# A change to a kernel

A Trainium2 kernel in raw Bass. Each change is traced through the code before it is run; then its result is given, and at the end why.

## The inputs

From the reference program:

~~~python
kernel_name = 'mk_conv_preact_d1_conv_nhwc768_r2_8650c2'
_drawn_inputs = setup_inputs
def setup_inputs(seed: int=0):
    np.random.seed(seed)
    _w = jnp.asarray
    def _rec_inputs():
        import jax
        import jax.numpy as jnp
        _gk = jax.random.key(seed)
        x = -0.0002221 + 1 * jax.random.normal(jax.random.fold_in(_gk, 1), (8, 32, 32, 384), jnp.float32)
        return x
    x = _rec_inputs()
    def _L0_conv_setup():
        import jax, jax.numpy as jnp
        import numpy as np
        DIM = 384
        NUM_BLOCKS = 4
        BLOCK = DIM // NUM_BLOCKS
        SCALE = 0.02
        def _block_mul(t, w):
            return jnp.einsum('...bd,bdk->...bk', t, w)
        key = jax.random.key(seed)
        ks = jax.random.split(key, 7)
        x = jax.random.normal(ks[0], (8, 32, 32, DIM), dtype=jnp.float32)
        w1 = SCALE * jax.random.normal(ks[1], (2, NUM_BLOCKS, BLOCK, BLOCK), dtype=jnp.float32)
        b1 = SCALE * jax.random.normal(ks[2], (2, NUM_BLOCKS, BLOCK), dtype=jnp.float32)
        w2 = SCALE * jax.random.normal(ks[3], (2, NUM_BLOCKS, BLOCK, BLOCK), dtype=jnp.float32)
        b2 = SCALE * jax.random.normal(ks[4], (2, NUM_BLOCKS, BLOCK), dtype=jnp.float32)
        lim = 1.0 / np.sqrt(DIM)
        bias_w = jax.random.uniform(ks[5], (DIM, DIM), minval=-lim, maxval=lim, dtype=jnp.float32)
        bias_b = jax.random.uniform(ks[6], (DIM,), minval=-lim, maxval=lim, dtype=jnp.float32)
        return {'x': x, 'w1': w1, 'b1': b1, 'w2': w2, 'b2': b2, 'bias_w': bias_w, 'bias_b': bias_b}
    _L0_conv_all = _L0_conv_setup()
    _L0_conv_in = {k: v for k, v in _L0_conv_all.items() if k in ('w1', 'b1', 'w2', 'b2', 'bias_w', 'bias_b')}
    del _L0_conv_all
    return {'x': x, 'L0_conv_w1': _L0_conv_in['w1'], 'L0_conv_b1': _L0_conv_in['b1'], 'L0_conv_w2': _L0_conv_in['w2'], 'L0_conv_b2': _L0_conv_in['b2'], 'L0_conv_bias_w': _L0_conv_in['bias_w'], 'L0_conv_bias_b': _L0_conv_in['bias_b']}
def setup_inputs(seed=0):
    import zlib
    import numpy as np
    out = dict(_drawn_inputs(seed))
    spreads = {}
    factors = {'L0_conv_b1': 8.0}
    for name, (base, spread) in spreads.items():
        noise = np.random.default_rng([zlib.crc32(name.encode()), seed]).standard_normal(out[name].shape)
        drawn = base * np.exp(spread * noise) if base else spread * noise
        out[name] = jnp.asarray(drawn.astype(out[name].dtype))
    for name, factor in factors.items():
        out[name] = (out[name] * factor).astype(out[name].dtype)
    return out
~~~

## The kernel

This version passes the check below. Parts that the changes do not touch are left out, as marked.

~~~python
import numpy as np
import concourse.bass as bass
from concourse import mybir
from contextlib import ExitStack
BATCHES, SIDE, CH = 8, 32, 384
BLOCKS, BC = 4, 96
GROUP = 12
TILES = 8
NT = 3
KT = NT + 1
# ... lines 11 to 16 stand in the diff
    for kind in range(2):
        for j in range(2):
            first = kind == 0 and j == 0
            for kw in range(17):
                c = np.cos(2 * np.pi * kw * w / SIDE) / ROOT
                s = -np.sin(2 * np.pi * kw * w / SIDE) / ROOT
                t = width[kind, 2 * j:2 * j + 2]
                half = np.sqrt(0.5)
# ... lines 25 to 44 left out
    height = np.zeros((SIDE, 16, 2))
    height[:, 0, 0] = 1
    height[:, 0, 1] = (-1.0) ** kh
    for q in range(1, 16):
        height[:, q, 0] = np.sqrt(2) * np.cos(2 * np.pi * kh * q / SIDE)
        height[:, q, 1] = np.sqrt(2) * np.sin(2 * np.pi * kh * q / SIDE)
    height /= ROOT
    hgt = np.zeros((2, TILES, 2, 2, 4, 4, SIDE))
    rows = height.reshape(SIDE, TILES, 2, 2)
# ... lines 54 to 59 stand in the diff
    xib = np.zeros_like(xia)
    for t in range(TILES):
        for j in range(2):
            q = 2 * t + j
            for x in range(2):
                for part in range(2):
                    xf[part, 0, t, j, x, part, x] = height[:, q, 0]
                    xia[part, x, :, part, t, j, x] = height[:, q, 0]
                    if q == 0:
                        xf[part, 1, t, j, x, part, x] = height[:, 0, 1]
                        xi[part, x, :, part, 64 + x] = height[:, 0, 1]
# ... lines 71 to 90 stand in the diff
    block3 = np.zeros((128, 128))
    for a in range(128):
        for b in range(128):
# ... lines 94 to 99 left out
H_SCALE = 32.0
Z_EVAC = 2.0 ** -7
H_EVAC = 1 / H_SCALE
G_EVAC = 2.0 ** -12
W_TOP = 8.0
TAB, TAB16 = {}, {}
TABW = TAB16W = 0
# ... lines 107 to 113 stand in the diff
    width, hgt, xf, xi, inv, const = fourier_tables()
    own, block3 = group_tables()
    tab = np.zeros((128, TABW))
    tab16 = np.zeros((128, TAB16W))
    def put(name, a):
        table, place = (tab, TAB) if name in TAB else (tab16, TAB16)
        table[:a.shape[0], place[name][0]:place[name][1]] = a.reshape(a.shape[0], -1)
# ... lines 121 to 125 left out
    inv = H_SCALE * inv.transpose(1, 0, 2)
# ... lines 127 to 136 left out
    mark_a = mark.copy()
    mark_a[1, 0, 0, 0, 15] = 1
    mark_a[2, :, :, 0, 15] = 1
    mark_a[2, 0, 0, 0, 15] = 0
# ... lines 141 to 148 stand in the diff
    return tab, np.stack([high, low], axis=1), marks.astype(np.float16)
def spectral_block_kernel(nc, x, w1, b1, b1h, w2, w2t, b2, bias_wt, bias_b, tab_d, tab16_d, marks_d, out):
    f32 = mybir.dt.float32
    f16 = mybir.dt.float16
# ... lines 153 to 155 left out
    AX = mybir.AxisListType
    ctx = ExitStack()
    with ctx:
        def sb(name, shape, dt=f32):
            return ctx.enter_context(nc.sbuf_tensor(name, shape, dt))
        def sem(name):
            return ctx.enter_context(nc.semaphore(name))
        x_sb = [sb(f"x_sb{p}", [128, TILES, CH]) for p in range(2)]
        yraw = sb("yraw", [128, NT, 2, 512])
        y = [sb(f"y{p}", [128, 2, KT, 2, 512], f16) for p in range(2)]
# ... lines 166 to 172 stand in the diff
        tab = sb("tab", [128, TABW])
        tab16 = sb("tab16", [128, 2, TAB16W], f16)
        w1R = sb("w1R", [128, 2, BLOCKS, 2, BC], f16)
        w1I = sb("w1I", [128, 2, BLOCKS, 2, BC], f16)
# ... lines 177 to 186 stand in the diff
        qv = sb("qv", [128, NT + 1])
        var = sb("var", [128, NT])
# ... lines 189 to 195 stand in the diff
        peaks2 = sb("peaks2", [128, 3])
        power = sb("power", [128, 2])
        s1 = sb("s1", [128, 1])
# ... lines 199 to 214 left out
        w2T = view(g_words, 1536, BC, BLOCKS, 2, BC + 3)
        banks = [ctx.enter_context(nc.psum_tensor(f"bank{i}", [128, 512], f32)) for i in range(8)]
        y_bank = banks[0:2]
        b_bank = banks[2:5]
        c_bank = banks[5:8]
        def rho_bank(j, more):
# ... lines 221 to 230 stand in the diff
        width_in = sem("width_in")
        consts_in = sem("consts_in")
# ... lines 233 to 256 left out
        y_raw = sem("y_raw")
        y_sq = sem("y_sq")
# ... lines 259 to 264 left out
        z_prod, zh_ready, zl_ready = sem("z_prod"), sem("zh_ready"), sem("zl_ready")
        spec_prod = sem("spec_prod")
# ... lines 267 to 280 stand in the diff
            return tab16[0:rows, :, TAB16[name][0]:TAB16[name][1]]
        width = T("width").rearrange("k (a m) -> k a m", a=2)
# ... lines 283 to 289 stand in the diff
        rowscale = T("rowscale")
        coef = T("coef")
        def w1_loads():
            for q in range(3):
                for ri in range(2):
                    yield w1raw[q:128:4, 0:3, ri, :], w1[ri, 0:3].rearrange("b (i q) n -> q i b n", q=3)[q]
# ... lines 296 to 301 left out
        def w2_loads():
# ... lines 303 to 307 left out
            for row in range(2):
                yield w2raw[BC + 1 + row:BC + 2 + row, :, 0, :], bias_b.rearrange("(o b n) -> o b n", o=1, b=BLOCKS)
            for blk in range(BLOCKS):
                yield w2T[:, blk, 0, BC:BC + 1], b2[0, blk, :].rearrange("(n o) -> n o", o=1)
        def bias_loads():
            for q in range(3):
                yield biasraw[q:128:4, :, :], bias_wt[0:288, :].rearrange("(b i q) n -> q i b n", q=3, b=3)[q]
# ... lines 315 to 339 stand in the diff
                    w2f[0:BC + 3].rearrange("k b a n -> k (b a n)"), w2scale[0:BC + 3, :])
        block = ctx.enter_context(nc.Block())
        @block.sync
        def _(sp):
            def load(b, p):
                for h in range(2):
                    sp.dma_start(x_sb[p][:, 4 * h:4 * h + 4, :].rearrange("p t c -> p (t c)"),
                                 x[b, :, h * 4 * CH:(h + 1) * 4 * CH]).then_inc(x_loaded[p][h], 16)
# ... lines 348 to 351 left out
            for dst, src in w1_loads():
                sp.dma_start(dst, src).then_inc(w1_in, 16)
            sp.dma_start(tab[:, WIDTH_COLS:TABW], tab_d[:, WIDTH_COLS:TABW]).then_inc(consts_in, 16)
            sp.wait_ge(zeroed, N_ZERO)
            with nc.allow_non_contiguous_dma(reason="one column of 96 per block"):
                for dst, src in w2_loads():
                    sp.dma_start(dst, src).then_inc(w2_in, 16)
            for dst, src in bias_loads():
                sp.dma_start(dst, src).then_inc(bias_in, 16)
            sp.dma_start(tab16[:, :, :], tab16_d).then_inc(tables_in, 16)
            for dst, src in b1_loads():
                sp.dma_start(dst, src).then_inc(b1_in, 16)
            load(1, 1)
            for dst, src in mark_loads():
                sp.dma_start(dst, src).then_inc(marks_in, 16)
# ... lines 367 to 386 left out
            for h in range(2):
                sp.wait_ge(stored[h], 16 * BATCHES + 16 * TILES // 2)
        @block.tensor
        def _(pe):
            def mm(o, lhsT, rhs, start, stop, **kw):
                return nc.tensor.matmul(o, lhsT, rhs, start=start, stop=stop, **kw)
            def p1(b, p, m, first=False):
                h, ct = m // NT, m % NT
                if m >= 2 or not first:
                    pe.wait_ge(y_raw, Y_ITEMS * b + m - 1)
                if m == 0 and not first:
                    pe.wait_ge(dve_step, NSTEP * (b - 1) + VAR_READ)
# ... lines 399 to 402 left out
                for i in range(4):
                    t = 4 * h + i
                    src = x_sb[p][:, t, 128 * ct:128 * ct + 128]
                    last = mm(y_bank[m % 2][:, 128 * i:128 * i + 128], src, width[:, 0 if t == 0 else 1, :], True, True)
                last.then_inc(y_prod, 1)
# ... lines 408 to 410 left out
            def mean(b):
                pe.wait_ge(y_raw, Y_ITEMS * (b + 1))
                pe.wait_ge(dve_step, NSTEP * b + MEANS)
                group_mean(mc, 0).then_inc(mean_prod, 1)
            def variance(b):
                pe.wait_ge(dve_step, NSTEP * b + MOMENTS)
                group_mean(qv, 8).then_inc(var_prod, 1)
            def mm3(o, S, W, start, stop, **kw):
                mm(o, S[0], W[0], start, False, **kw)
                mm(o, S[0], W[1], False, False, **kw)
                return mm(o, S[1], W[0], False, stop, **kw)
            def c1(b, p, first):
# ... lines 423 to 427 left out
                for u in range(9):
# ... lines 429 to 437 left out
                    bank = b_bank[u % 3]
                    if u < 8:
                        half, t = u // 4, u % 4
                        for k in range(2):
                            blk = 2 * half + k
# ... lines 443 to 472 stand in the diff
                pe.wait_ge(zl_ready, 9 * b + u + 1)
                rows = BC if u in SHORT_UNITS else 128
                table = xf if u == 8 else height[:, :, int(u in SHORT_UNITS), :]
                mm3(c_bank[u % 3][0:rows, 0:CH], [table[:, s, 0:rows] for s in range(2)],
                    [z[:, s, u, :] for s in range(2)], True, True).then_inc(spec_prod, 1)
            def p4(b, p, more, first):
                for j in range(10):
                    if j == 4:
                        c2_bias(b, p, 0 if more else 2, more, first)
                    if j == 3 and more:
                        pe.wait_ge(y_raw, Y_ITEMS * (b + 2))
# ... lines 484 to 488 left out
                    elif j > 4:
                        pe.wait_ge(rhoh_ready, 10 * b + j - 4)
                        pe.wait_ge(rhol_ready, 10 * b + j - 4)
# ... lines 492 to 494 left out
                    bank = rho_bank(j, more)
                    if j < 8:
                        K = BC if j in SHORT_UNITS else 128
                        for c in range(4):
                            last = mm3(bank[0:BC, 128 * c:128 * c + 128], [r[0:K, s, j, BC * c:BC * c + BC] for s in range(2)],
                                       [heightT[0:K, s, int(j in SHORT_UNITS), :] for s in range(2)], True, True)
                    else:
                        for c in range(2):
                            blk = 2 * (j - 8) + c
                            last = mm3(bank[0:BC, 132 * c:132 * c + 132], [r[:, s, 8, BC * blk:BC * blk + BC] for s in range(2)],
                                       [xi[:, s, :] for s in range(2)], True, True)
                    last.then_inc(rho_prod, 1)
# ... lines 507 to 547 stand in the diff
            def image(b, p, more=True, first=False):
                c1(b, p, first)
# ... lines 550 to 560 left out
                pe.wait_ge(rhoh_ready, 10 * b + 10)
                pe.wait_ge(rhol_ready, 10 * b + 10)
# ... lines 563 to 570 stand in the diff
                    if gi == 1 and more:
                        mean(b + 1)
                    if gi == 3 and more:
                        variance(b + 1)
                p6(b, range(EARLY, TILES))
# ... lines 576 to 582 left out
            for k in range(2):
                for blk in range(BLOCKS):
                    M = BC + 3 if k == 0 else BC
                    last = mm(c_bank[k][0:M, 96 * blk:96 * blk + 96], w2T[:, blk, k, 0:M], w2raw[0:BC, blk, 1, :], True, True)
                last.then_inc(w2_prod, 1)
# ... lines 588 to 593 left out
        def _(pool):
# ... lines 595 to 599 left out
            def all_peak(own, over_all):
                nc.gpsimd.partition_all_reduce(over_all, own, 128, bass.bass_isa.ReduceOp.max).then_inc(peak_reduced, 1)
# ... lines 602 to 618 left out
            (high, rest), src, scale = w2_parts
            do(nc.gpsimd.tensor_scalar(src, src, scale, None, ALU.mult))
            do(nc.gpsimd.tensor_copy(high, src))
            nc.gpsimd.tensor_tensor(rest, src, high, ALU.subtract).then_inc(w2_ready, 1)
        @block.scalar
        def _(act):
# ... lines 625 to 639 stand in the diff
            def y_high(b, p, ct):
                act.wait_ge(dve_step, NSTEP * b + CENTRED)
# ... lines 642 to 659 stand in the diff
                    nc.scalar.activation(z[:, 0, u, :], b_bank[u % 3][:, 0:CH], ACT.Copy, scale=Z_EVAC).then_inc(zh_ready, 1)
                r_high(b, 0)
                for m in range(8):
                    if more and m < Y_ITEMS:
                        y_copy(b + 1, m)
                    r_high(b, m + 1)
                    if first and m == 1:
# ... lines 667 to 686 stand in the diff
                g_high(b, 0, more)
                if more:
# ... lines 689 to 694 left out
                for gi in range(4, 7):
                    if more:
                        y_high(b + 1, 1 - p, gi - 4)
# ... lines 698 to 704 stand in the diff
                square(0, ct)
            std(0)
            for s in range(2):
                act.wait_ge(w1r_ready, s + 1)
                nc.scalar.activation(w1I[:, s, :, 1, :], w1R[:, s, :, 0, :], ACT.Copy).then_inc(w1i_ready, 1)
                nc.scalar.activation(w1I[:, s, :, 0, :], w1R[:, s, :, 1, :], ACT.Copy, scale=-1.0).then_inc(w1i_ready, 1)
# ... lines 711 to 718 left out
        def _(dve):
            def stat(b, k):
                dve.wait_ge(dve_step, NSTEP * b + k)
# ... lines 722 to 779 stand in the diff
                flat = "k a m -> k (a m)"
                low(y[p][:, 1, ct, :, :].rearrange(flat), yraw[:, ct, :, :].rearrange(flat), rstd[:, ct:ct + 1],
                    y[p][:, 0, ct, :, :].rearrange(flat)).then_inc(yl_ready, 1)
            def spectrum_sum(b, u):
                rows = BC if u in SHORT_UNITS else 128
                dve.wait_ge(spec_prod, 9 * b + u + 1)
                nc.vector.scalar_tensor_tensor(out=rsum[0:rows, u, :], in0=c_bank[u % 3][0:rows, 0:CH], scalar=H_EVAC,
                                               in1=b1s[0:rows, u // 4, :], op0=ALU.mult, op1=ALU.add).then_inc(spec_sum, 1)
            def r_low(b, u):
                rows = BC if u in SHORT_UNITS else 128
                dve.wait_ge(spec_sum, 9 * b + u + 1)
# ... lines 791 to 806 stand in the diff
                    dve.wait_ge(stored[t // 4], 16 * b + 16)
                nc.vector.scalar_tensor_tensor(out=o_sb[:, t, :], in0=o_bank[t % 4][:, 0:CH], scalar=unscale[:, :], in1=x_sb[p][:, t, :],
                                               op0=ALU.mult, op1=ALU.add).then_inc(o_ready, 1)
            def image(b, p, more=True, first=False):
                for u in range(9):
                    dve.wait_ge(z_prod, 9 * b + u + 1)
                    dve.wait_ge(zh_ready, 9 * b + u + 1)
                    low(z[:, 1, u, :], b_bank[u % 3][:, 0:CH], Z_EVAC, z[:, 0, u, :]).then_inc(zl_ready, 1)
# ... lines 815 to 821 left out
                for u in range(1, 9):
                    spectrum_sum(b, u)
                    r_low(b, u - 1)
                    if first and u == 3:
# ... lines 826 to 846 stand in the diff
                if more:
                    moments(b + 1)
# ... lines 849 to 859 left out
                g_low(b, 7, more)
                for t in range(EARLY, TILES):
# ... lines 862 to 871 stand in the diff
            def do(ins):
                steps[0] += 1
# ... lines 874 to 883 left out
            def first_scale():
# ... lines 885 to 889 left out
                nc.vector.tensor_tensor(extreme[:, 0:2], extreme[:, 0:2], coef[:, 0:2], ALU.mult).then_inc(peak_ready, 1)
# ... lines 891 to 895 left out
            def weight_low(dst, src, scale, ready):
                dve.wait_ge(ready, 1)
                low(dst[1], src, scale, dst[0]).then_inc(ready, 1)
            def second_forms():
# ... lines 900 to 905 left out
                nc.vector.tensor_tensor(w2f[0:BC, :, 3, :], w2raw[0:BC, :, 0, :], v_bank[0:BC], ALU.subtract).then_inc(w2_forms, 1)
                nc.vector.tensor_scalar(w2f[BC:BC + 3, :, 2, :], w2raw[BC:BC + 3, :, 1, :], rowscale[BC:BC + 3, :], None, ALU.mult).then_inc(w2_forms, 1)
            def largest_weight():
                dve.wait_ge(w2_forms, 2)
                nc.vector.tensor_reduce(extreme[0:BC + 3, 2:3], w2f[0:BC + 3, :, :, :], AX.XYZ, ALU.max, apply_absolute_value=True).then_inc(second_largest, 1)
            def largest_bias():
                dve.wait_ge(bias_in, 16 * N_BIAS)
                nc.vector.tensor_reduce(extreme[:, 3:4], biasraw[:, :, :], AX.XY, ALU.max, apply_absolute_value=True).then_inc(second_largest, 1)
            def second_scales():
# ... lines 915 to 920 left out
                nc.vector.tensor_scalar(unscale[:, :], unscale[:, :], 1 / (G_EVAC * H_SCALE), None, ALU.mult).then_inc(s2_ready, 1)
# ... lines 922 to 924 left out
            nc.vector.tensor_scalar(w1_high, w1_src, w1_scale, None, ALU.mult).then_inc(w1r_ready, 1)
# ... lines 926 to 938 left out
    return np.array([[h for q in (2 * t, 2 * t + 1) for h in ((0, SIDE // 2) if q == 0 else (q, SIDE - q))] for t in range(TILES)])
def kernel(x, L0_conv_w1, L0_conv_b1, L0_conv_w2, L0_conv_b2, L0_conv_bias_w, L0_conv_bias_b):
    import concourse.bacc as bacc
    from concourse.bass_utils import run_bass_kernel_spmd
    rows = rows_of_tiles()
# ... lines 944 to 948 left out
    tab, tab16, marks = constants()
# ... lines 950 to 962 left out
    got = run_bass_kernel_spmd(nc, [arrays], core_ids=[0]).results[0]["out_0"]
    got = got.reshape(BATCHES, 4, SIDE, TILES, CH).transpose(0, 3, 1, 2, 4)
# ... lines 965 to 969 left out
~~~

## The check

Each version is built for the chip and then run in the instruction-level simulator with its race detector on. The run must end, and the outputs must be finite and agree with the reference within bounds. A version can fail by a data race, a semaphore race, a deadlock, NaN or inf, wrong values, a read of memory that it has not written, or a refusal by the build. The simulator fills memory that was never written with NaN and refuses most reads of bytes that still belong to an earlier tile.

## Change 1, to the kernel above

~~~diff
--- before.py
+++ after.py
@@ -11,6 +11,9 @@
 PIX = SIDE * SIDE
 GN_EPS = 1e-5
 ROOT = float(np.sqrt(SIDE))
+def by_unit(a):
+    a = np.moveaxis(a, -3, -1)
+    return np.stack([a[..., 0, :, :, :], np.roll(a[..., 1, :, :, :], 1, axis=-3)], axis=-4)
 def fourier_tables():
     w = np.arange(SIDE)
     width = np.zeros((2, 4, SIDE, 2, 2, 2, 16))
@@ -54,6 +57,7 @@
     for slot in range(4):
         for kind in range(2 if slot < 3 else 1):
             hgt[kind, :, :, :, slot, slot] = rows.transpose(1, 2, 3, 0)
+    hgt = hgt.transpose(0, 4, 2, 3, 1, 5, 6)
     xf = np.zeros((2, 2, TILES, 2, 2, 2, 2, SIDE))
     xi = np.zeros((2, 2, SIDE, 2, 66))
     xia = np.zeros((2, 2, SIDE, 2, TILES, 2, 2))
@@ -71,20 +75,19 @@
                     else:
                         xf[part, 1, t, j, x, 1 - part, x] = height[:, q, 1] * (1 if part == 0 else -1)
                         xib[part, x, :, part, t, j, x] = height[:, q, 1]
-    xi[..., 0:32] = xia.reshape(2, 2, SIDE, 2, 32)
-    xi[..., 32:64] = xib.reshape(2, 2, SIDE, 2, 32)
+    xi[..., 0:32] = np.moveaxis(xib, 4, 6).reshape(2, 2, SIDE, 2, 32)
+    xi[..., 32:64] = np.moveaxis(xia, 4, 6).reshape(2, 2, SIDE, 2, 32)
+    xf = np.moveaxis(xf, 2, 4)
     back = width.copy()
     back[..., 0:15] *= 2
-    width = width.reshape(2, 128, 2, 64)
-    back = back.reshape(2, 128, 2, 64)
-    inv = np.zeros((3, 128, 128))
-    for n, (kind, odd) in enumerate(((0, 0), (1, 0), (1, 1))):
-        r, i = back[kind, :, 0].T, back[kind, :, 1].T
-        inv[n] = np.concatenate([i, r] if odd else [r, i])
     const = np.zeros((2, TILES, 2, 2))
     for t in range(TILES):
-        got = width[0 if t == 0 else 1].sum(0).reshape(2, 2, 2, 16)[..., 15]
+        got = width[0 if t == 0 else 1].reshape(128, 2, 2, 2, 16).sum(0)[..., 15]
         const[:, t] = np.where(np.abs(got) < 1e-9, 0, got)
+    width = by_unit(width.reshape(2, 128, 2, 4, 4, 4)).reshape(2, 128, 2, 64)
+    back = by_unit(back.reshape(2, 128, 2, 4, 4, 4)).reshape(2, 128, 2, 64)
+    inv = back.reshape(2, 128, 128).transpose(0, 2, 1)
+    const = np.moveaxis(const, 1, 3)
     return width, hgt.reshape(2, 128, 128), xf.reshape(128, 128), xi.reshape(128, 132), inv, const.reshape(64)
 def group_tables():
     own = np.zeros((128, 128))
@@ -107,7 +110,7 @@
 for _name, _wide in (("width", 256), ("own", 128), ("block3", 128), ("const", 64), ("rowscale", 1), ("coef", 5)):
     TAB[_name] = (TABW, TABW + _wide)
     TABW += _wide
-for _name, _wide in (("height", 256), ("xf", 128), ("xi", 132), ("heightT", 256), ("inv", 384), ("inv_low", 384)):
+for _name, _wide in (("height", 256), ("xf", 128), ("xi", 132), ("heightT", 256), ("inv", 256), ("inv_low", 256)):
     TAB16[_name] = (TAB16W, TAB16W + _wide)
     TAB16W += _wide
 def constants():
@@ -141,8 +144,9 @@
     mark_b = mark.copy()
     mark_b[0, 0, 0, :, 15] = 0
     extra = np.zeros((3, 32))
-    extra[1, 15] = 1
-    marks = np.concatenate([mark_a.reshape(3, 512), mark_b.reshape(3, 512), extra], axis=1)
+    extra[1, 12] = 1
+    units_a, units_b = (m.reshape(3, TILES, 4, 4, 4).transpose(0, 3, 4, 2, 1).reshape(3, 4, 128) for m in (mark_a, mark_b))
+    marks = np.concatenate([units_b[:, 3], units_a.reshape(3, 512), extra], axis=1)
     tab = tab.astype(np.float32)
     high = tab16.astype(np.float16)
     low = (tab16 - high).astype(np.float16)
@@ -166,7 +170,7 @@
         z = sb("z", [128, 2, 9, CH], f16)
         rsum = sb("rsum", [128, 9, CH])
         r = sb("r", [128, 2, 9, CH], f16)
-        rho = sb("rho", [128, 2, BLOCKS, 2, 2, 512], f16)
+        rho = sb("rho", [128, 2, BLOCKS, 2, 5 * 128], f16)
         rhoX = sb("rhoX", [128, 2, BLOCKS, 2, 32], f16)
         g = sb("g", [128, 2, TILES, CH], f16)
         o_sb = sb("o_sb", [128, TILES, CH])
@@ -177,10 +181,10 @@
         biasw = sb("biasw", [128, 2, 3, CH], f16)
         w2s = sb("w2s", [128, 2, BLOCKS, 4, BC], f16)
         b1s = sb("b1s", [128, 3, CH])
-        sumsq = sb("sumsq", [128, NT])
+        sumsq = sb("sumsq", [128, 2, NT])
         sX = sb("sX", [128, NT])
-        xs1 = sb("xs1", [128, NT, 64])
-        xs2 = sb("xs2", [128, NT, 64])
+        xs1 = sb("xs1", [128, NT, 2, 32])
+        xs2 = sb("xs2", [128, NT, 2, 32])
         mc = sb("mc", [128, NT + 1])
         mg = sb("mg", [128, NT])
         dev = sb("dev", [128, NT])
@@ -189,7 +193,7 @@
         std_t = sb("std_t", [128, NT])
         rstd = sb("rstd", [128, NT])
         newton = sb("newton", [128, NT])
-        junk = sb("junk", [128, 960])
+        junk = sb("junk", [128, 768])
         extreme = sb("extreme", [128, 5])
         b1small = sb("b1small", [2 * BLOCKS, BC])
         peaks1 = sb("peaks1", [128, 2])
@@ -221,10 +225,6 @@
             return (*b_bank, *(y_bank if more else c_bank[0:2]))[j % 5]
         EARLY = 3
         o_bank = [*b_bank, y_bank[1]]
-        def g_halves(gi):
-            low, high = slice(0, 64), slice(64, 128)
-            q, part = gi // 2, gi % 2
-            return (high if part else low, low, 2 * q), (low if part else high, high, 2 * q + 1)
         def g_bank(gi, more):
             return y_bank[gi] if gi < 2 and not more else c_bank[gi % 3]
         x_loaded = [[sem(f"x_loaded{p}{h}") for h in range(2)] for p in range(2)]
@@ -267,14 +267,13 @@
         spec_sum = sem("spec_sum")
         rh_ready, rl_ready = sem("rh_ready"), sem("rl_ready")
         rho_prod, rhoh_ready, rhol_ready = sem("rho_prod"), sem("rhoh_ready"), sem("rhol_ready")
-        rhoB_ready = sem("rhoB_ready")
         g_prod, gh_ready, gl_ready = sem("g_prod"), sem("gh_ready"), sem("gl_ready")
         o_prod = sem("o_prod")
         o_ready = sem("o_ready")
         SHORT_UNITS = (3, 7)
         Y_ITEMS = 2 * NT
-        MEANS, MOMENTS, VAR_READ, CENTRED = 4, 14, 15, 22
-        NSTEP = 22
+        MEANS, MOMENTS, VAR_READ, CENTRED = 4, 15, 16, 23
+        NSTEP = 23
         def T(name, rows=128):
             if name in TAB:
                 return tab[0:rows, TAB[name][0]:TAB[name][1]]
@@ -283,7 +282,7 @@
         height = T("height").rearrange("k s (a m) -> k s a m", a=2)
         heightT = T("heightT").rearrange("k s (a m) -> k s a m", a=2)
         xf, xi = T("xf"), T("xi")
-        inv, inv_low = (T(name).rearrange("k s (a m) -> k s a m", a=3) for name in ("inv", "inv_low"))
+        inv, inv_low = (T(name).rearrange("k s (a m) -> k s a m", a=2) for name in ("inv", "inv_low"))
         own = T("own")
         block3 = T("block3")
         const = T("const")
@@ -315,25 +314,31 @@
             yield biasraw[3:128:4, :, :], bias_wt[288:384, :].rearrange("(i b) n -> i b n", b=3)
         def mark_loads():
             for blk in range(BLOCKS):
-                yield rho[BC:BC + 3, 0, blk, 0, :, :].rearrange("k a m -> k (a m)"), marks_d[:, 0:1024]
-                yield rhoX[BC:BC + 3, 0, blk, 0, :], marks_d[:, 1024:1056]
+                yield rho[BC:BC + 3, 0, blk, 0, :], marks_d[:, 0:640]
+                yield rhoX[BC:BC + 3, 0, blk, 0, :], marks_d[:, 640:672]
         N_W1, N_B1, N_W2, N_BIAS, N_MARK = (len(list(loads())) for loads in (w1_loads, b1_loads, w2_loads, bias_loads, mark_loads))
         N_ZERO = 6
         WIDTH_COLS = TAB["width"][1]
-        def rho_ab(s, j):
-            half, t = j // 4, j % 4
-            return rho[0:BC, s, 2 * half:2 * half + 2, :, :, :].rearrange("k b a x m -> k (b a) x m")[:, :, 0, t:512:4]
-        def rho_blocks(s, half):
-            return rho[0:BC, s, 2 * half:2 * half + 2, :, :, :].rearrange("k b a x (c p) -> k (b a) x c p", p=16)
+        def place(part, t):
+            return (t + part) % 4
+        def rho_places(s, half):
+            return rho[0:BC, s, 2 * half:2 * half + 2, :, :].rearrange("k b a (e m) -> k (b a) e m", m=128)
+        def rho_unit(s, j):
+            return rho_places(s, j // 4)[:, :, 1 + j % 4, 0:96 if j in SHORT_UNITS else 128]
+        def rho_sums(j, bank):
+            return bank[0:BC, :].rearrange("k (c m) -> k c m", m=128)[:, :, 0:96 if j in SHORT_UNITS else 128]
+        def full_units(ct):
+            one = yraw[:, ct, 0, 0:384]
+            return bass.AP(one.tensor, one.offset, [one.ap[0], [640, 2], one.ap[1]])
         def block_columns(bank, blk):
             if blk < 3:
                 return bank[:, 128 * blk:128 * blk + 128].rearrange("p (i q) -> p i q", q=4)[:, :, 0:3]
             return bank[:, 3:CH:4].rearrange("p (q i) -> p i q", q=3)
         def rho_x(s, j, bank):
-            bs = slice(2 * (j - 8), 2 * (j - 8) + 2)
+            places = rho_places(s, j - 8)
             src = bank[0:BC, 0:264].rearrange("k (c m) -> k c m", m=66)
-            ab = rho[0:BC, s, bs, :, :, :].rearrange("k b a x m -> k (b a x m)")[:, 15:4096:16].rearrange("k (c m) -> k c m", m=64)
-            return ab, rhoX[0:BC, s, bs, :, 15:32:16].rearrange("k b a m -> k (b a) m"), src[:, :, 0:64], src[:, :, 64:66]
+            return [(places[:, :, 0, 96:128], src[:, :, 0:32]), (places[:, :, 4, 96:128], src[:, :, 32:64]),
+                    (rhoX[0:BC, s, 2 * (j - 8):2 * (j - 8) + 2, :, 12:14].rearrange("k b a m -> k (b a) m"), src[:, :, 64:66])]
         w1_parts = ([w1R[:, s, :, :, :].rearrange("k b a n -> k (b a n)") for s in range(2)], w1raw.rearrange("k b a n -> k (b a n)"), s1[:, :])
         bias_parts = ([biasw[:, s, :, :].rearrange("k b n -> k (b n)") for s in range(2)], biasraw.rearrange("k b n -> k (b n)"), sbias[:, :])
         w2_parts = ([w2s[0:BC + 3, s, :, :, :].rearrange("k b a n -> k (b a n)") for s in range(2)],
@@ -443,30 +448,32 @@
                             K = 128 if blk < 3 else BC
                             o = bank[:, 192 * k:192 * k + 192]
                             for part, w in ((0, w1R), (1, w1I)):
-                                S = [y[p][0:K, s, blk, part, t:512:4] for s in range(2)]
+                                at = 128 * place(part, t)
+                                S = [y[p][0:K, s, blk, part, at:at + 128] for s in range(2)]
                                 W = [w[0:K, s, blk, :, :].rearrange("k a n -> k (a n)") for s in range(2)]
                                 last = mm3(o, S, W, part == 0, part == 1)
                     else:
-                        for part in range(2):
-                            for blk in range(BLOCKS):
-                                K = 128 if blk < 3 else BC
-                                S = [y[p][0:K, s, blk, :, :].rearrange("k a n -> k (a n)")[:, 15:1024:16] for s in range(2)]
+                        for blk in range(BLOCKS):
+                            K = 128 if blk < 3 else BC
+                            columns = [[y[p][0:K, s, blk, of, 480 - 384 * of:512 - 384 * of] for s in range(2)] for of in range(2)]
+                            for part, of in ((0, 0), (0, 1), (1, 0), (1, 1)):
+                                at = 64 * part + 32 * of
                                 W = [w1R[0:K, s, blk, part, :] for s in range(2)]
-                                last = mm3(bank[64 * part:64 * part + 64, 96 * blk:96 * blk + 96], S, W, True, True)
+                                last = mm3(bank[at:at + 32, 96 * blk:96 * blk + 96], columns[of], W, True, True)
                     last.then_inc(z_prod, 1)
             def p3(b, u, first):
                 if first and u == 0:
                     pe.wait_ge(tables_in, 16)
                     pe.wait_ge(w2_forms, 2)
                 if u == 0:
-                    pe.wait_ge(gh_ready, 16 * b + 14)
-                    pe.wait_ge(gl_ready, 16 * b + 14)
+                    pe.wait_ge(gh_ready, 8 * b + 7)
+                    pe.wait_ge(gl_ready, 8 * b + 7)
                 elif u == 1:
-                    pe.wait_ge(gh_ready, 16 * b + 16)
-                    pe.wait_ge(gl_ready, 16 * b + 16)
+                    pe.wait_ge(gh_ready, 8 * b + 8)
+                    pe.wait_ge(gl_ready, 8 * b + 8)
                 elif u == 2:
-                    pe.wait_ge(gh_ready, 16 * b + 12)
-                    pe.wait_ge(gl_ready, 16 * b + 12)
+                    pe.wait_ge(gh_ready, 8 * b + 6)
+                    pe.wait_ge(gl_ready, 8 * b + 6)
                 else:
                     pe.wait_ge(spec_sum, 9 * b + u - 2)
                 pe.wait_ge(zh_ready, 9 * b + u + 1)
@@ -507,41 +514,40 @@
             def c2_bias(b, p, gi, more, first, cts=range(NT)):
                 if first and gi == 0:
                     pe.wait_ge(bias_ready, 2)
-                q, part = gi // 2, gi % 2
                 if gi < 2 and not more:
                     pass
                 elif gi < 3:
                     pe.wait_ge(spec_sum, 9 * b + 7 + gi)
                 else:
-                    pe.wait_ge(gh_ready, 16 * b + 16 + 2 * (gi - 2))
-                    pe.wait_ge(gl_ready, 16 * b + 16 + 2 * (gi - 2))
+                    pe.wait_ge(gh_ready, 8 * b + 8 + gi - 2)
+                    pe.wait_ge(gl_ready, 8 * b + 8 + gi - 2)
                 for ct in cts:
-                    mm3(g_bank(gi, more)[:, 0:CH], [y[p][:, s, ct, part, 128 * q:128 * q + 128] for s in range(2)],
+                    mm3(g_bank(gi, more)[:, 0:CH], [y[p][:, s, ct, :, :].rearrange("k a n -> k (a n)")[:, gi:1024:8] for s in range(2)],
                         [biasw[:, s, ct, :] for s in range(2)], ct == 0, False, skip_group_check=True)
             def c2_rho(b, gi, more, first):
                 if first and gi == 0:
                     pe.wait_ge(w2_ready, 1)
                     pe.wait_ge(marks_in, 16 * N_MARK)
-                q, part = gi // 2, gi % 2
                 bank = g_bank(gi, more)
                 for blk in range(BLOCKS):
                     columns = block_columns(bank, blk)
-                    parts = [(columns, rho[:, :, blk, ri, part, 128 * q:128 * q + 128], ri, 2 * part + ri) for ri in range(2)]
-                    if gi == 1:
-                        parts += [(columns[0:32], rhoX[:, :, blk, ri, :], ri, ri) for ri in range(2)]
-                    for o, S, ri, w in parts:
+                    for ri in range(2):
                         K = BC + 3 if ri == 0 else BC
-                        mm(o, S[0:K, 0], w2s[0:K, 0, blk, w, :], False, False, skip_group_check=True)
-                        mm(o, S[0:K, 0], w2s[0:K, 1, blk, w, :], False, False, skip_group_check=True)
-                        last = mm(o, S[0:BC, 1], w2s[0:BC, 0, blk, w, :], False, blk == BLOCKS - 1 and o is parts[-1][0], skip_group_check=True)
+                        for of, w, rows in ((0, 0, K), (0, 1, K), (1, 0, BC)):
+                            if gi == 0:
+                                mm(columns[64:96], rhoX[0:rows, of, blk, ri, :], w2s[0:rows, w, blk, ri, :], False, False, skip_group_check=True)
+                            for part in range(2):
+                                at = 128 * (1 - part) + gi
+                                last = mm(columns[64 * part:64 * part + 64], rho[0:rows, of, blk, ri, at:at + 505:8],
+                                          w2s[0:rows, w, blk, 2 * part + ri, :], False, blk == BLOCKS - 1 and ri == 1 and of == 1, skip_group_check=True)
                 last.then_inc(g_prod, 1)
             def p6(b, tiles):
                 for t in tiles:
                     if t >= 4:
                         pe.wait_ge(o_ready, 8 * b + 8 + t - 3)
-                    pe.wait_ge(gh_ready, 16 * b + 16 + 4 * (t // 2) + 4)
-                    pe.wait_ge(gl_ready, 16 * b + 16 + 4 * (t // 2) + 4)
-                    bank, table = o_bank[t % 4][:, 0:CH], 0 if t == 0 else 1 + t % 2
+                    pe.wait_ge(gh_ready, 8 * b + 8 + t + 1)
+                    pe.wait_ge(gl_ready, 8 * b + 8 + t + 1)
+                    bank, table = o_bank[t % 4][:, 0:CH], 0 if t == 0 else 1
                     mm(bank, inv[:, 0, table, :], g[:, 0, t, :], True, False)
                     mm(bank, inv[:, 1, table, :], g[:, 0, t, :], False, False)
                     mm(bank, inv_low[:, 0, table, :], g[:, 1, t, :], False, True).then_inc(o_prod, 1)
@@ -563,8 +569,6 @@
                 for gi in range(8):
                     if gi >= 3:
                         c2_bias(b, p, gi, more, first)
-                    if gi == 1:
-                        pe.wait_ge(rhoB_ready, 4 * b + 4)
                     if gi == 7:
                         p6(b, range(EARLY))
                     c2_rho(b, gi, more, first)
@@ -625,15 +629,18 @@
             def y_copy(b, m):
                 h, ct = m // NT, m % NT
                 act.wait_ge(y_prod, Y_ITEMS * b + m + 1)
-                nc.scalar.activation(yraw[:, ct, :, 256 * h:256 * h + 256].rearrange("k a (t m) -> k t a m", t=4),
-                                     y_bank[m % 2][:, :].rearrange("k (t a m) -> k t a m", t=4, a=2), ACT.Copy).then_inc(y_raw, 1)
+                nc.scalar.activation(yraw[:, ct, :, :].rearrange("k a (m t) -> k (a m) t", t=TILES)[:, :, 4 * h:4 * h + 4],
+                                     y_bank[m % 2][:, :].rearrange("k (t m) -> k m t", t=4), ACT.Copy).then_inc(y_raw, 1)
             def square(b, ct):
                 act.wait_ge(y_raw, Y_ITEMS * b + NT + ct + 1)
+                columns = yraw[:, ct, :, :].rearrange("k a m -> k (a m)")
                 if ct:
-                    act.wait_ge(y_sq, NT * b + ct)
-                nc.scalar.activation(junk[:, :].rearrange("k (a m) -> k a m", m=15),
-                                     yraw[:, ct, :, :].rearrange("k a (c m) -> k (a c) m", m=16)[:, :, 0:15],
-                                     ACT.Square, accum_out=sumsq[:, ct:ct + 1]).then_inc(y_sq, 1)
+                    act.wait_ge(y_sq, 2 * NT * b + 2 * ct)
+                nc.scalar.activation(junk[:, 0:768].rearrange("k (a m) -> k a m", m=384), full_units(ct),
+                                     ACT.Square, accum_out=sumsq[:, 0, ct:ct + 1]).then_inc(y_sq, 1)
+                act.wait_ge(y_sq, 2 * NT * b + 2 * ct + 1)
+                nc.scalar.activation(junk[:, 0:192].rearrange("k (a m) -> k a m", m=96), columns[:, 384:640].rearrange("k (a m) -> k a m", m=128)[:, :, 0:96],
+                                     ACT.Square, accum_out=sumsq[:, 1, ct:ct + 1]).then_inc(y_sq, 1)
             def std(b):
                 act.wait_ge(dve_step, NSTEP * b + VAR_READ)
                 nc.scalar.activation(std_t[:, :], var[:, :], ACT.Sqrt).then_inc(std_ready, 1)
@@ -642,18 +649,13 @@
                 nc.scalar.activation(y[p][:, 0, ct, :, :], yraw[:, ct, :, :], ACT.Copy, scale=rstd[:, ct:ct + 1]).then_inc(yh_ready, 1)
             def g_high(b, gi, more):
                 act.wait_ge(g_prod, 8 * b + gi + 1)
-                for rows, src, tile in g_halves(gi):
-                    nc.scalar.activation(g[rows, 0, tile, :], g_bank(gi, more)[src, 0:CH], ACT.Copy, scale=G_EVAC).then_inc(gh_ready, 1)
+                nc.scalar.activation(g[:, 0, gi, :], g_bank(gi, more)[:, 0:CH], ACT.Copy, scale=G_EVAC).then_inc(gh_ready, 1)
             def r_high(b, u):
                 rows = BC if u in SHORT_UNITS else 128
                 act.wait_ge(spec_sum, 9 * b + u + 1)
                 nc.scalar.activation(r[0:rows, 0, u, :], rsum[0:rows, u, :], ACT.Relu).then_inc(rh_ready, 1)
             def weight_high(dst, src, scale, ready):
                 nc.scalar.activation(dst[0], src, ACT.Copy, scale=scale).then_inc(ready, 1)
-            def copy_b(b, half):
-                act.wait_ge(rhoh_ready, 10 * b + 4 * half + 4)
-                v = rho_blocks(0, half)
-                nc.scalar.activation(v[:, :, 1, :, 0:15], v[:, :, 0, :, 0:15], ACT.Copy).then_inc(rhoB_ready, 1)
             def image(b, p, more=True, first=False):
                 for u in range(9):
                     act.wait_ge(z_prod, 9 * b + u + 1)
@@ -667,20 +669,18 @@
                         act.wait_ge(s2_ready, 1)
                         weight_high(*bias_parts, bias_ready)
                 for j in range(10):
-                    if j == 4:
-                        copy_b(b, 0)
                     act.wait_ge(rho_prod, 10 * b + j + 1)
                     bank = rho_bank(j, more)
-                    if j == 8:
-                        act.wait_ge(rhoh_ready, 10 * b + 8)
-                        act.wait_ge(rhol_ready, 10 * b + 8)
-                    if j < 8:
-                        nc.scalar.activation(rho_ab(0, j), bank[0:BC, :].rearrange("k (c m) -> k c m", m=128), ACT.Copy, scale=H_EVAC).then_inc(rhoh_ready, 1)
+                    if j in SHORT_UNITS:
+                        both = rho_places(0, j // 4)[:, :, 0:5:4, 0:96]
+                        sums = bank[0:BC, :].rearrange("k (c o m) -> k c o m", o=1, m=128)[:, :, :, 0:96].to_broadcast([BC, 4, 2, 96])
+                        nc.scalar.activation(both, sums, ACT.Copy, scale=H_EVAC).then_inc(rhoh_ready, 1)
+                    elif j < 8:
+                        nc.scalar.activation(rho_unit(0, j), rho_sums(j, bank), ACT.Copy, scale=H_EVAC).then_inc(rhoh_ready, 1)
                     else:
-                        xab, xc, src_ab, src_c = rho_x(0, j, bank)
-                        nc.scalar.activation(xc, src_c, ACT.Copy, scale=H_EVAC)
-                        nc.scalar.activation(xab, src_ab, ACT.Copy, scale=H_EVAC).then_inc(rhoh_ready, 1)
-                copy_b(b, 1)
+                        for to, of in rho_x(0, j, bank):
+                            last = nc.scalar.activation(to, of, ACT.Copy, scale=H_EVAC)
+                        last.then_inc(rhoh_ready, 1)
                 if more:
                     square(b + 1, 0)
                     square(b + 1, 1)
@@ -698,7 +698,7 @@
                     g_high(b, gi, more)
                 g_high(b, 7, more)
             act.wait_ge(zeroed, N_ZERO)
-            nc.scalar.activation(std_t[:, :], sumsq[:, :], ACT.Sqrt).then_inc(gh_ready, 16)
+            nc.scalar.activation(std_t[:, :], sumsq[:, 0, :], ACT.Sqrt).then_inc(gh_ready, 8)
             for m in range(Y_ITEMS):
                 y_copy(0, m)
             for ct in range(NT):
@@ -722,58 +722,60 @@
             def step(ins):
                 ins.then_inc(dve_step, 1)
             def xcols():
-                return yraw[:, :, :, :].rearrange("k c a m -> k c (a m)")[:, :, 15:1024:16]
-            constb = const.rearrange("k (o m) -> k o m", o=1).to_broadcast([128, NT, 64])
+                return yraw[:, :, :, :].rearrange("k c a (e m) -> k c (a e) m", m=128)[:, :, 3:5, 96:128]
+            constb = const.rearrange("k (o a m) -> k o a m", o=1, a=2).to_broadcast([128, NT, 2, 32])
             def bc(a):
-                return a[:, 0:NT].rearrange("k (c o) -> k c o", o=1).to_broadcast([128, NT, 64])
+                return a[:, 0:NT].rearrange("k (c o m) -> k c o m", o=1, m=1).to_broadcast([128, NT, 2, 32])
             def low(out, value, factor, high):
                 return nc.vector.scalar_tensor_tensor(out=out, in0=value, scalar=factor, in1=high, op0=ALU.mult, op1=ALU.subtract)
             def channel_means(b):
                 dve.wait_ge(y_raw, Y_ITEMS * (b + 1))
-                step(nc.vector.tensor_tensor(xs1[:, :, :], xcols(), constb, ALU.mult))
+                step(nc.vector.tensor_tensor(xs1[:, :, :, :], xcols(), constb, ALU.mult))
                 stat(b, 1)
-                step(nc.vector.tensor_reduce(mc[:, 0:NT], xs1[:, :, :], AX.X, ALU.add))
+                step(nc.vector.tensor_reduce(mc[:, 0:NT], xs1[:, :, :, :], AX.XY, ALU.add))
                 stat(b, 2)
                 step(nc.vector.tensor_scalar(mc[:, 0:NT], mc[:, 0:NT], 1.0 / PIX, None, ALU.mult))
                 stat(b, 3)
                 step(nc.vector.tensor_reduce(mc[:, NT:NT + 1], mc[:, 0:NT], AX.X, ALU.add))
-                step(nc.vector.tensor_tensor(xs1[:, :, :], bc(mc), constb, ALU.mult))
+                step(nc.vector.tensor_tensor(xs1[:, :, :, :], bc(mc), constb, ALU.mult))
                 stat(b, 5)
-                step(nc.vector.tensor_tensor(xs1[:, :, :], xcols(), xs1[:, :, :], ALU.subtract))
+                step(nc.vector.tensor_tensor(xs1[:, :, :, :], xcols(), xs1[:, :, :, :], ALU.subtract))
                 stat(b, 6)
-                step(nc.vector.tensor_tensor(xs2[:, :, :], xs1[:, :, :], xs1[:, :, :], ALU.mult))
+                step(nc.vector.tensor_tensor(xs2[:, :, :, :], xs1[:, :, :, :], xs1[:, :, :, :], ALU.mult))
                 stat(b, 7)
-                step(nc.vector.tensor_reduce(sX[:, :], xs2[:, :, :], AX.X, ALU.add))
+                step(nc.vector.tensor_reduce(sX[:, :], xs2[:, :, :, :], AX.XY, ALU.add))
             def moments(b):
                 stat(b, 8)
-                dve.wait_ge(y_sq, NT * (b + 1))
-                step(nc.vector.scalar_tensor_tensor(out=sX[:, :], in0=sumsq[:, :], scalar=2.0, in1=sX[:, :], op0=ALU.mult, op1=ALU.add))
+                dve.wait_ge(y_sq, 2 * NT * (b + 1))
+                step(nc.vector.scalar_tensor_tensor(out=sX[:, :], in0=sumsq[:, 0, :], scalar=2.0, in1=sX[:, :], op0=ALU.mult, op1=ALU.add))
                 dve.wait_ge(mean_prod, b + 1)
                 step(nc.vector.tensor_copy(mg[:, :], y_bank[0][:, 0:NT]))
-                stat(b, 10)
+                stat(b, 9)
+                step(nc.vector.scalar_tensor_tensor(out=sX[:, :], in0=sumsq[:, 1, :], scalar=2.0, in1=sX[:, :], op0=ALU.mult, op1=ALU.add))
+                stat(b, 11)
                 step(nc.vector.tensor_tensor(dev[:, :], mc[:, 0:NT], mg[:, :], ALU.subtract))
-                stat(b, 11)
+                stat(b, 12)
                 step(nc.vector.tensor_tensor(dev[:, :], dev[:, :], dev[:, :], ALU.mult))
-                stat(b, 12)
+                stat(b, 13)
                 step(nc.vector.scalar_tensor_tensor(out=qv[:, 0:NT], in0=sX[:, :], scalar=1.0 / PIX, in1=dev[:, :], op0=ALU.mult, op1=ALU.add))
-                stat(b, 13)
+                stat(b, 14)
                 step(nc.vector.tensor_reduce(qv[:, NT:NT + 1], qv[:, 0:NT], AX.X, ALU.add))
             def scales(b):
                 dve.wait_ge(var_prod, b + 1)
                 step(nc.vector.tensor_scalar(var[:, :], y_bank[0][:, 8:8 + NT], GN_EPS, None, ALU.add))
                 dve.wait_ge(std_ready, b + 1)
                 step(nc.vector.reciprocal(rstd[:, :], std_t[:, :]))
-                stat(b, 16)
+                stat(b, 17)
                 step(nc.vector.tensor_tensor(newton[:, :], rstd[:, :], rstd[:, :], ALU.mult))
-                stat(b, 17)
+                stat(b, 18)
                 step(nc.vector.tensor_tensor(newton[:, :], newton[:, :], var[:, :], ALU.mult))
-                stat(b, 18)
+                stat(b, 19)
                 step(nc.vector.tensor_scalar(newton[:, :], newton[:, :], -0.5, 1.5, ALU.mult, ALU.add))
-                stat(b, 19)
+                stat(b, 20)
                 step(nc.vector.scalar_tensor_tensor(out=rstd[:, :], in0=rstd[:, :], scalar=Y_SCALE, in1=newton[:, :], op0=ALU.mult, op1=ALU.mult))
-                step(nc.vector.tensor_tensor(xs1[:, :, :], bc(mg), constb, ALU.mult))
-                stat(b, 21)
-                step(nc.vector.tensor_tensor(xcols(), xcols(), xs1[:, :, :], ALU.subtract))
+                step(nc.vector.tensor_tensor(xs1[:, :, :, :], bc(mg), constb, ALU.mult))
+                stat(b, 22)
+                step(nc.vector.tensor_tensor(xcols(), xcols(), xs1[:, :, :, :], ALU.subtract))
             def y_low(b, p, ct):
                 dve.wait_ge(dve_step, NSTEP * b + CENTRED)
                 dve.wait_ge(yh_ready, NT * b + ct + 1)
@@ -791,16 +793,11 @@
                 dve.wait_ge(rh_ready, 9 * b + u + 1)
                 nc.vector.scalar_tensor_tensor(out=r[0:rows, 1, u, :], in0=rsum[0:rows, u, :], scalar=0.0, in1=r[0:rows, 0, u, :],
                                                op0=ALU.max, op1=ALU.subtract).then_inc(rl_ready, 1)
-            def copy_b(b, half):
-                dve.wait_ge(rhol_ready, 10 * b + 4 * half + 4)
-                v = rho_blocks(1, half)
-                nc.vector.tensor_copy(v[:, :, 1, :, 0:15], v[:, :, 0, :, 0:15]).then_inc(rhoB_ready, 1)
             def g_low(b, gi, more):
                 dve.wait_ge(g_prod, 8 * b + gi + 1)
-                for n, (rows, src, tile) in enumerate(g_halves(gi)):
-                    dve.wait_ge(gh_ready, 16 * b + 16 + 2 * gi + n + 1)
-                    nc.vector.scalar_tensor_tensor(out=g[rows, 1, tile, :], in0=g[rows, 0, tile, :], scalar=-1 / G_EVAC, in1=g_bank(gi, more)[src, 0:CH],
-                                                   op0=ALU.mult, op1=ALU.add).then_inc(gl_ready, 1)
+                dve.wait_ge(gh_ready, 8 * b + 8 + gi + 1)
+                nc.vector.scalar_tensor_tensor(out=g[:, 1, gi, :], in0=g[:, 0, gi, :], scalar=-1 / G_EVAC, in1=g_bank(gi, more)[:, 0:CH],
+                                               op0=ALU.mult, op1=ALU.add).then_inc(gl_ready, 1)
             def add_x(b, p, t):
                 dve.wait_ge(o_prod, 8 * b + t + 1)
                 if t % 4 == 0:
@@ -826,21 +823,19 @@
                         weight_low(*bias_parts, bias_ready)
                 r_low(b, 8)
                 for j in range(10):
-                    if j == 4:
-                        copy_b(b, 0)
                     dve.wait_ge(rho_prod, 10 * b + j + 1)
                     dve.wait_ge(rhoh_ready, 10 * b + j + 1)
                     bank = rho_bank(j, more)
                     if j < 8:
-                        low(rho_ab(1, j), bank[0:BC, :].rearrange("k (c m) -> k c m", m=128), H_EVAC, rho_ab(0, j)).then_inc(rhol_ready, 1)
+                        low(rho_unit(1, j), rho_sums(j, bank), H_EVAC, rho_unit(0, j)).then_inc(rhol_ready, 1)
+                        if j in SHORT_UNITS:
+                            dve.wait_ge(rhol_ready, 10 * b + j + 1)
+                            places = rho_places(1, j // 4)
+                            nc.vector.tensor_copy(places[:, :, 0, 0:96], places[:, :, 4, 0:96])
                     else:
-                        if j == 8:
-                            dve.wait_ge(rhol_ready, 10 * b + 8)
-                        xab, xc, src_ab, src_c = rho_x(1, j, bank)
-                        hab, hc, _, _ = rho_x(0, j, bank)
-                        low(xc, src_c, H_EVAC, hc)
-                        low(xab, src_ab, H_EVAC, hab).then_inc(rhol_ready, 1)
-                copy_b(b, 1)
+                        for (to, of), (high, _) in zip(rho_x(1, j, bank), rho_x(0, j, bank)):
+                            last = low(to, of, H_EVAC, high)
+                        last.then_inc(rhol_ready, 1)
                 if more:
                     channel_means(b + 1)
                 g_low(b, 0, more)
@@ -862,10 +857,10 @@
                     add_x(b, p, t)
             nc.vector.memset(w1raw[:, :, :, :], 0.0).then_inc(w1_zeroed, 1)
             for a in (w2T[:, :, 0, BC:BC + 3], w2raw[96:99, :, :, :], w2f[96:99, :, :, :], rhoX[0:BC, :, :, :, :],
-                      extreme[:, :], sumsq[:, :]):
+                      extreme[:, :], sumsq[:, :, :]):
                 nc.vector.memset(a, 0.0).then_inc(zeroed, 1)
             nc.vector.memset(qv[:, :], 0.0).then_inc(o_ready, 8)
-            nc.vector.memset(dev[:, :], 0.0).then_inc(gl_ready, 16)
+            nc.vector.memset(dev[:, :], 0.0).then_inc(gl_ready, 8)
             nc.vector.memset(mg[:, :], 0.0).then_inc(stored[0], 16)
             nc.vector.memset(newton[:, :], 0.0).then_inc(stored[1], 16)
             steps = [0]
~~~

### Trace

1. Hunks in order.
   - `by_unit` is added; `hgt`, `xf`, `xi`, `width`, `back`, `const` and the marks are permuted; `inv` goes from three tables to two.
   - `rho` becomes [128,2,4,2,640]; `sumsq` [128,2,3]; `xs1`/`xs2` [128,3,2,32]; `junk` 768 columns.
   - `g_halves`, `rhoB_ready` and both `copy_b` go. The step constants become 15, 16, 23, 23.
   - New views: `place`, `rho_places`, `rho_unit`, `rho_sums`, `full_units`, and a new `rho_x`.
   - PE: `c1`, waits in `p3`, `c2_bias`, `c2_rho`, `p6`. ACT: `y_copy`, `square`, `g_high`, rho evacuation. DVE: statistics, `g_low`, rho lows. `gh_ready` and `gl_ready` count 8 per image, not 16.

2. Column order. Old flat index within a part: tile T*64 + X*16 + kw. `by_unit` takes (part, X, kw//4, kw%4) to (part, kw//4, kw%4, X) and rolls part 1 by one along kw//4. `y_copy` writes `"k a (m t) -> k (a m) t"`, t=8, so a column is m*8+T. A place is therefore 128 columns, kw%4*32 + X*8 + T. kw=15 sits at columns 96:128 of unit 3: part 0 place 3, part 1 place 0 (flat place 4). `place(part, t) = (t+part)%4` agrees. In `c1`, `480 - 384*of` gives 480:512 and 96:128, which agrees too.

3. Do the tables follow? `hgt` after the transpose has rows (slot, j, x, T) = slot*32+X*8+T, and kind 1 lacks slot 3, so rows 0:96 serve unit 3. `xf` moves T behind j, x, so its rows are part*64+of*32+X*8+T, as `at = 64 * part + 32 * of` writes z unit 8. `const` becomes (part, j, x, T), matching flat places 3 and 4 in `xcols`. `inv` rows are part-major in `by_unit` order, matching the output rows of `c2_bias`: `gi:1024:8` gives 128 columns, 64 per part. The table index is kind 0 for t=0, else 1. The lines placing these in `tab` and `tab16` are left out.

4. rho. Unit t goes to place 1+t; part 0 reads `128+gi` onward, i.e. places 1–4, and part 1 reads places 0–3. For gi=7 the last slice is 135:640, within 640. Place 0 must hold unit 3 for part 1: columns 0:96 from the short unit, 96:128 from `rho_x` using `xi` columns 0:32, now `xib`; place 4 takes `xia`. High: one ACT writes places 0 and 4 (`0:5:4`) from a source broadcast with step 0, shape [96,4,2,96] on both sides. Low: place 4 is written, then copied to place 0. Every column of both halves is written before `c2_rho`.

5. Is the unsignalled `tensor_copy` ordered? Its source is covered by `dve.wait_ge(rhol_ready, 10*b+j+1)`, 4 or 8 for b=0. Its destination is read by PE after `rhol_ready` 10*b+10, raised by a later DVE instruction, j=9. The Trainium skill's PSUM page calls the VectorE queue strict FIFO, and j=9 itself comes behind waits on PE and ACT. The old `low(xc, ...)` without an increment needed that same in-order completion, so this is not a new kind of dependence.

6. Were the removed waits needed? `rhoB_ready` guarded copies that no longer exist. The j=8 waits guarded column 15, which both the units and xi wrote. Now short units stop at 96 and xi starts there, so the bytes are disjoint. ACT for xi against DVE reading highs of unit 7: again 0:96 versus 96:128.

7. Marks: 128+512+32 = 672, loaded as 0:640 and 640:672. Place 0 takes `units_b[:,3]`. Parts share places 1–3, where a and b are equal, since the printed lines differ only at kw=15. `extra[1,12]`: i = 3*4+X, X=0, hence 12; `rhoX` 12:14 is X=0,1. It is applied at T=0, part 1, output rows 64:96, with weights `ri`, as old gi=1 did.

8. Semaphores of g. Initial 8. `p3` u=0 needs gi=6 of the image before: 8+8(b-1)+7 = 8b+7. u=1: gi=7, 8b+8. u=2: gi=5, 8b+6. All match. `c2_bias` gi=3 needs gi=0: 8b+9. `p6` t: 8b+9+t; at gi=7, t is 0–2, so no cycle arises.

9. Step counts. `channel_means` 8; `moments` 9 sX, 10 mg, 11 sX, 12 dev, 13 dev², 14 qv, 15 reduce; `scales` 16 var, 17 reciprocal, 18–20 newton, 21 rstd, 22 xs1, 23 xcols. `stat(b, 9)` orders the second sX, 11 orders mg into dev, 13 covers qv, 17–20 chain newton, 22 covers xs1. `VAR_READ` 16 and `CENTRED` 23 agree.

10. `square`: six increments per image. The second call waits 2*NT*b+2*ct+1, the next ct waits 2*ct+2; `junk` is thereby serial. Columns: 0:384 and 640:1024, then 384:480 and 512:608, which is 960 columns, exactly the former 64*15. `moments` waits for 2*NT*(b+1).

11. PSUM. In `c1`, every 32-row group at 0, 32, 64, 96 finishes its three matmuls before another starts in that quadrant, so a cleared bit harms no open sum. The operand start at 96 with M=32 is new. The Trainium skill's TensorE page lists output starts 0/32/64/96 as column tiles, so it is legal for the chip; the builder's own rule is not visible. `c2_rho` adds onto bits set by the 128-row bias matmul, so 64- and 32-row pieces accumulate.

12. Operand shapes. `xcols` and its partners have three free dimensions; `AX.XY` reduces two and leaves [128,3]. `full_units` builds [640,2],[1,384] within one partition row, ending at 1024. SBUF: `rho` shrinks by 12 KiB a partition, so space is no concern. The zero list still has six entries.

13. Weighing. No fault appears in layout, counts or ordering. The riskiest new access is place 0 of the low half, closed by `pe.wait_ge(rhol_ready, 10 * b + 10)`; what remains open is the builder's view of the output at partition 96 and the left-out constant lines. The forecast is a pass.

Verdict before the run: it passes the check (chance of passing: 77 in 100).

### Result

The version passed the check. It also gave the right result on a Trainium2 chip.

## Why change 1 passed

A near version failed with a data race:

~~~text
PsumBankConflict: PSUM bank conflict (core 0): Activation READ(bank5) and the earlier PE WRITE(bank5) both use PSUM bank 5, partitions 64-95, and nothing orders them: the earlier instruction is PE instruction #438 and engine Activation is only synchronized with PE instructions through #437.
Prior Instruction I-799 :  PE Matmult out=[dt.float32@bank5_set+32771:[[512, 32], [4, 32], [128, 3]]] in=[dt.float16@w2s_set+1248:[[3072, 96], [1, 96]], dt.float16@rhoX_set+480:[[512, 96], [1, 32]]] start_tensor_calc=False stop_tensor_calc=False tile_size=(128, 32) tile_position=(0, 64) 
[cut]
~~~

From that version to this one:

~~~diff
--- before.py
+++ after.py
@@ -535,10 +535,10 @@
                         K = BC + 3 if ri == 0 else BC
                         for of, w, rows in ((0, 0, K), (0, 1, K), (1, 0, BC)):
+                            if gi == 0:
+                                mm(columns[64:96], rhoX[0:rows, of, blk, ri, :], w2s[0:rows, w, blk, ri, :], False, False, skip_group_check=True)
                             for part in range(2):
                                 at = 128 * (1 - part) + gi
                                 last = mm(columns[64 * part:64 * part + 64], rho[0:rows, of, blk, ri, at:at + 505:8],
                                           w2s[0:rows, w, blk, 2 * part + ri, :], False, blk == BLOCKS - 1 and ri == 1 and of == 1, skip_group_check=True)
-                            if gi == 0:
-                                mm(columns[64:96], rhoX[0:rows, of, blk, ri, :], w2s[0:rows, w, blk, ri, :], False, False, skip_group_check=True)
                 last.then_inc(g_prod, 1)
             def p6(b, tiles):
~~~

The tightest place is the end of `c2_rho`. `last.then_inc(g_prod, 1)` frees the bank for `g_high` and `g_low`, so `last` must be the final matmul issued into it. With `gi == 0` an extra `rhoX` matmul writes `columns[64:96]`. Here it comes before the `for part in range(2)` loop, so the final instruction is the `part` 1 matmul bound to `last`. The Trainium skill's TensorE page says matmuls complete in program order, so one increment on the last covers all earlier ones.

The near version issued the `rhoX` matmul after that loop, without binding it to `last`. Its message names PE #438: partition 64 (32771 = 64·512 + 3), `rhoX_set+480`, `w2s_set+1248`. These are `of` 1, `blk` 3, `ri` 1, the very last pass. Activation was synchronised only through #437, and its read of bank5, `c_bank[0]`, is likely the one in `g_high`. The deciding rule comes from the message: a PSUM bank used by two engines needs an order. The skill's PSUM page says the same per bank and quadrant, and that the chip raises an error.

The kernel before the change kept `rhoX` in `parts`, where the third and final matmul of every part was assigned to `last`.

The trace in hindsight. The forecast was right. The passing view rested on steps 4 to 11, whose counts hold when recounted: place slices up to 640, 672 mark columns, 8 per image for `gh_ready`, 23 statistic steps and 960 squared columns. The decisive place was not tested, though: step 11 looked at `c2_rho` only for accumulation bits, and no step asked whether `last` is the final matmul issued when `gi == 0`. Step 13 named place 0 of `rho` as the riskiest access instead. Steps 3 and 13 leaned on left-out constant lines, and step 7 on a left-out base `mark`. The pass settles those, and the open doubt about an output starting at partition 96 with 32 rows, which the build and the chip accepted.

To carry over. When a matmul is added to a group that ends in one semaphore increment, check on every branch that the increment sits on the last matmul issued into that bank, not merely on the last one bound to a variable.
